# A change to a kernel

A Trainium2 kernel in raw Bass for eight cores. Each change is traced through the code before it is run; then its result is given, and at the end why.

## The inputs

From the reference program:

~~~python
kernel_name = 'mk_seq_postln_d1_jaxref_4096_a620c1'
def setup_inputs(seed: int = 0):
    np.random.seed(seed)
    _w = jnp.asarray
    def _L0_attn_setup():
        import jax, jax.numpy as jnp
        import numpy as np
        from jax import lax
        BLOCK_LEN = 128
        NEG_INF = -1000000000.0
        key = jax.random.key(seed)
        ks = jax.random.split(key, 8)
        N, L, Dm = (2, 8192, 4096)
        W, H, dh = (1024, 16, 64)
        s = lambda fan: 1.0 / np.sqrt(fan)
        return {'inputs': jax.random.normal(ks[0], (N, L, Dm), jnp.float32), 'conv_w': jax.random.normal(ks[1], (3, Dm, 3 * W), jnp.float32) * s(3 * Dm), 'conv_b': jnp.zeros((3 * W,), jnp.float32), 'wq': jax.random.normal(ks[2], (W, H, dh), jnp.float32) * s(W), 'bq': jnp.zeros((H, dh), jnp.float32), 'wk': jax.random.normal(ks[3], (W, H, dh), jnp.float32) * s(W), 'bk': jnp.zeros((H, dh), jnp.float32), 'wv': jax.random.normal(ks[4], (W, H, dh), jnp.float32) * s(W), 'bv': jnp.zeros((H, dh), jnp.float32), 'wo': jax.random.normal(ks[5], (H, dh, W), jnp.float32) * s(H * dh), 'bo': jnp.zeros((W,), jnp.float32), 'proj_w': jax.random.normal(ks[6], (W, Dm), jnp.float32) * s(W), 'proj_b': jnp.zeros((Dm,), jnp.float32)}
    _L0_attn_in = _L0_attn_setup()
    def _L0_ffn_setup():
        import jax, jax.numpy as jnp
        import numpy as np
        B, L, H, Dh, M = (4, 2048, 16, 256, 1024)
        D = H * Dh
        key = jax.random.key(seed)
        kx, ku, kd, kp = jax.random.split(key, 4)
        x = jax.random.normal(kx, (B, L, D), dtype=jnp.float32)
        up = jax.random.normal(ku, (H, Dh, M), dtype=jnp.float32)
        down = jax.random.normal(kd, (H, M, Dh), dtype=jnp.float32)
        perm = jax.random.permutation(kp, D)
        return {'x': x, 'up': up, 'down': down, 'perm': perm}
    _L0_ffn_in = _L0_ffn_setup()
    _d = {
        "L0_attn_inputs": _L0_attn_in["inputs"],
        "L0_attn_conv_w": _L0_attn_in["conv_w"],
        "L0_attn_conv_b": _L0_attn_in["conv_b"],
        "L0_attn_wq": _L0_attn_in["wq"],
        "L0_attn_bq": _L0_attn_in["bq"],
        "L0_attn_wk": _L0_attn_in["wk"],
        "L0_attn_bk": _L0_attn_in["bk"],
        "L0_attn_wv": _L0_attn_in["wv"],
        "L0_attn_bv": _L0_attn_in["bv"],
        "L0_attn_wo": _L0_attn_in["wo"],
        "L0_attn_bo": _L0_attn_in["bo"],
        "L0_attn_proj_w": _L0_attn_in["proj_w"],
        "L0_attn_proj_b": _L0_attn_in["proj_b"],
        "L0_ffn_up": _L0_ffn_in["up"],
        "L0_ffn_down": _L0_ffn_in["down"],
        "L0_ffn_perm": _L0_ffn_in["perm"],
    }
    _x0 = _d["L0_attn_inputs"]
    _d["L0_attn_inputs"] = jax.random.normal(jax.random.fold_in(jax.random.key(seed), 1), (1, 8192, 4096), dtype=_x0.dtype)
    del _x0
    return _d
~~~

## The kernel

This version passes the check below. Lines that stand in the diff are not repeated here, as marked.

~~~python
import numpy as np
import ml_dtypes
import concourse.bass as bass
import concourse.mybir as mybir
from contextlib import ExitStack
from concourse.bass_utils import run_bass_kernel_spmd
F32 = mybir.dt.float32
BF16 = mybir.dt.bfloat16
I32 = mybir.dt.int32
AF = mybir.ActivationFunctionType
ALU = mybir.AluOpType
AX = mybir.AxisListType
NCORE = 8
T = 1024
D = 4096
W = 1024
H = 16
CO = 3072
NB = 8
NG = 8
GROUPS = ([(c, g) for g in range(NG) for c in (0, 1)]
          + [(c, g) for c in range(2, 23) for g in range(NG)]
          + [(23, g) for g in (4, 5, 6, 7, 1, 2, 3, 0)])
LAST = {c: max(i for i, cg in enumerate(GROUPS) if cg[0] == c) for c in range(24)}
TAIL = len(GROUPS) - NG
EVAC0 = {LAST[c] + 2: c for c in range(23)}
EVAC1 = {LAST[c] + (3 if c else 2): c for c in range(23)}
SEMS = ['cset', 'ck', 'xst0', 'xst1', 'xst2', 'xst3', 'xst4',
        'wst0', 'wst1', 'wst2', 'wld',
        'dve_v', 'dve_t', 'dve_u', 'act_u', 'pe_u', 'act_a', 'dve_ev',
        'dve_const', 'dve_khz',
        'pe_qkv', 'act_qkv',
# ... lines 33 to 50 stand in the diff
    if hf and h < RELOAD:
        owner = H - 1 - (RELOAD - 1 - h)
        return WSLOT[owner % NW], (3 if owner >= NW else 2)
    return WSLOT[h % NW], (2 if h >= NW else 1)
def bf(t, o32, *shape):
    n = int(np.prod(shape))
    ap = t[:, o32:o32 + n // 2].bitcast(BF16)
    return fold(ap, shape)
def f32(t, o32, *shape):
    n = int(np.prod(shape))
    return fold(t[:, o32:o32 + n], shape)
def fold(ap, shape):
    if len(shape) == 1:
        return ap
    names = [f"d{i}" for i in range(len(shape))]
    return ap.rearrange("p (" + " ".join(names) + ") -> p " + " ".join(names),
                        **{n: s for n, s in zip(names, shape)})
class Mem:
    def __init__(self, nc, ent):
        self.nc = nc
        self.dram(nc)
        sb = lambda n, s, d: ent(nc.sbuf_tensor(n, s, d))
        self.c_ident = sb("c_ident", [128, 128], BF16)
        self.c_mask = sb("c_mask", [128, 128], BF16)
        self.c_perm = sb("c_perm", [128, 32], I32)
        self.c_convb = sb("c_convb", [128, 24], F32)
        self.c_bq = sb("c_bq", [128, 8], F32)
        self.c_bqs = sb("c_bqs", [128, 8], F32)
        self.c_bk = sb("c_bk", [128, 8], F32)
        self.c_bv = sb("c_bv", [128, 8], F32)
# ... lines 81 to 87 stand in the diff
        AR = sb("AR", [128, 52256], F32)
        AR1 = AR[:, 0:16384]
        AR2 = AR[:, 16384:32768]
        AR3 = AR[:, 32768:45056]
        SC = AR[:, 45056:49152]
        SC2 = AR[:, 49152:50720]
        self.PS = ent(nc.psum_tensor("PS", [128, 8, 512], F32))
        self.V = bf(AR, 0, 32, 4, 512)
        self.xstage5 = f32(AR, 32768, 5, 2, 2, 513)
        self.wstage = f32(AR, 45056, 3, 3, 512)
        self.U = bf(AR, 49664, 2, 4, 4, 128)
        self.Uf = bf(AR, 49664, 2, 4, 512)
        self.tsum = f32(AR, 51712, 512)
        self.half = sb("half", [128, 512], F32)[:, :]
        self.qh = bf(AR1, 0, 8, 1024)
        self.khLz = f32(AR1, 4096, 4096)
        self.khHz = f32(AR1, 8192, 4096)
        self.khL = bf(AR1, 4096, 8, 1024)
        self.khH = bf(AR1, 8192, 8, 1024)
        self.vh = bf(AR1, 12288, 8, 1024)
        self.R = f32(AR, 0, NR, 2, 512)
        self.Wring = bf(AR, 24576, NW, 4096)
        self.Wup = bf(AR, 24576, NW, 2, 2, 1024)[:, :, 0, :, :]
# ... lines 111 to 123 stand in the diff
        self.pw = bf(AR2, 0, 4, 8, 1024)
        self.qkv = bf(AR3, 0, 24, 1024)
# ... lines 126 to 145 stand in the diff
        self.d_wk = ein("wk", [W, W], F32)
        self.d_wv = ein("wv", [W, W], F32)
        self.d_bq = ein("bq", [128, 8], F32)
        self.d_bk = ein("bk", [128, 8], F32)
# ... lines 150 to 170 stand in the diff
           + [('k', m, tt) for m in range(8) for tt in range(2)]
           + [('v', b, mh) for b in range(NB) for mh in range(2)])
def tensor_prog(t, M, S):
    for i, (c, g) in enumerate(GROUPS):
        t.wait_ge(S['act_u'], i + 1)
        t.wait_ge(S['dve_u'], i + 1)
        if c < 2:
            t.wait_ge(S['dve_v'], 2 * g + 2)
        elif i == 0 or GROUPS[i - 1][0] != c:
            t.wait_ge(S['dve_ev'], 2 * (c - 1))
        for k in range(4):
            for j, u in enumerate((0, 2, 3, 1)):
                mm = t.matmul(M.bank((c % 2) * 4 + j), M.U[:, i % 2, u, k, :],
                              M.V[:, g * 4 + k, j, :],
                              start=(i % 8 == 0 and k == 0) if c > 1 else (g == 0 and k == 0),
                              stop=(i == LAST[c] and k == 3))
        mm.then_inc(S['pe_u'], 1)
    for i, (kind, a, b) in enumerate(QKV_SEQ):
        if i == 0:
            t.wait_ge(S['wld'], 16)
            t.wait_ge(S['dve_ev'], 46)
        if i == 16:
            t.wait_ge(S['wld'], 32)
        if i == 32:
            t.wait_ge(S['wld'], 48)
            t.wait_ge(S['dve_ev'], 48)
        if i >= 2:
            t.wait_ge(S['act_qkv'], i - 1)
        for k in range(8):
            if kind == 'q':
                l, r = M.wq[:, k, a * 128:(a + 1) * 128], M.qkv[:, k, b * 512:(b + 1) * 512]
            elif kind == 'k':
                l, r = M.wk[:, k, a * 128:(a + 1) * 128], M.qkv[:, 8 + k, b * 512:(b + 1) * 512]
            else:
                l, r = M.qkv[:, 16 + k, a * 128:(a + 1) * 128], M.wv[:, k, b * 512:(b + 1) * 512]
            mm = t.matmul(M.bank(i % 2), l, r, start=(k == 0), stop=(k == 7))
        mm.then_inc(S['pe_qkv'], 1)
    def scores(it):
        b, hg, pr = it // 2, it % 2, it % 2
        sc8 = M.scores(pr).rearrange("p (j n) -> p j n", j=8)
        if it >= 2:
            t.wait_ge(S['act_exp'], it - 1)
        for hl in range(8):
            h = hg * 8 + hl
            kh = M.khH if h % 2 else M.khL
            t.matmul(sc8[:, hl, :], M.qh[:, h // 2, b * 128:(b + 1) * 128],
                     kh[:, h // 2, b * 128:(b + 1) * 128],
                     start=(hl % 4 == 0), stop=False)
        for hl in range(8):
            mm = t.matmul(sc8[:, hl, :], M.c_ident[:, :], M.c_mask[:, :],
                          start=False, stop=(hl % 4 == 3))
# ... lines 222 to 232 stand in the diff
        for hl in range(8):
            mm = t.transpose(M.ptbank[pr][:, hl * 128:(hl + 1) * 128],
# ... lines 235 to 243 stand in the diff
            mm = t.matmul(ob[off:off + 64, hl // 2, :],
                          M.vh[:, b, h * 64:(h + 1) * 64], M.pT4[:, pr, hl, :],
# ... lines 246 to 251 stand in the diff
        for kc in range(8):
            mm = t.matmul(M.PS[:, 1, mo:mo + 1], M.wo[:, kc, mo * 128:(mo + 1) * 128],
                          M.c_bvb[:, kc:kc + 1], start=(kc == 0), stop=(kc == 7))
    mm.then_inc(S['pe_bvwo'], 1)
    for i in range(16):
        m, tt = i // 2, i % 2
        if i == 0:
            t.wait_ge(S['dve_bvwo'], 1)
        if i >= 2:
            t.wait_ge(S['act_wo'], i - 1)
        for c in range(8):
            mm = t.matmul(M.bank(i % 2), M.wo[:, c, m * 128:(m + 1) * 128],
                          M.o[:, c, tt * 512:(tt + 1) * 512],
                          start=(c == 0), stop=(c == 7))
        mm.then_inc(S['pe_wo'], 1)
    def fin_mean(k, bank):
        t.wait_ge(S['act_fq'], k + 1)
        t.matmul(M.bank(bank), M.c_onesf[0:64, :], M.half[0:64, :],
                 start=True, stop=True).then_inc(S['pe_fm'], 1)
    def fin_sq(k, bank):
        if bank == 7:
            t.wait_ge(S['dve_f'], 4 * k + 1)
        t.matmul(M.bank(bank), M.c_onesf[64:128, :], M.half[64:128, :],
                 start=True, stop=True).then_inc(S['pe_fe'], 1)
    def colsums(s, q, first, last):
        for j in range(2):
            t.matmul(M.PS[0:64, 6, :], M.c_ones[:, :], s[:, j, :],
                     start=(first and j == 0), stop=(last and j == 1))
        for j in range(2):
            mm = t.matmul(M.PS[64:128, 6, :], M.c_ones[:, :], q[:, j, :],
                          start=(first and j == 0), stop=(last and j == 1),
                          tile_position=(0, 64))
        return mm
    def stats(p):
        t.wait_ge(S['act_sq'], p + 1)
        if p == 16:
            t.wait_ge(S['act_fq'], 1)
# ... lines 289 to 299 stand in the diff
            mm = t.matmul(M.bank(i % 4), M.pw[:, n // 8, k, (n % 8) * 128:(n % 8 + 1) * 128],
                          M.ao[:, k, hf * 512:(hf + 1) * 512],
                          start=(k == 0), stop=(k == 7))
        mm.then_inc(S['pe_pj'], 1)
        if i % 2 and i >= 5:
            stats((i - 5) // 2)
        if i == 39:
            fin_mean(0, 4)
            fin_sq(0, 5)
    def up(n):
        slot, load = wslot(n)
        t.wait_ge(S[f'wl{slot}'], 16 * load)
        t.wait_ge(S['dve_yp'], n + 1)
        if n == 0:
            t.wait_ge(S['dve_s1'], 64)
        for mp in range(4):
            turn = 4 * n + mp
            if turn >= 2:
                t.wait_ge(S['act_g'], turn - 1)
            for m in range(2):
                col = (2 * mp + m) * 128
                for kc in range(2):
                    mm = t.matmul(M.bank(2 * (turn % 2) + m),
                                  M.Wup[:, slot, kc, col:col + 128], M.yp[:, n % 4, kc, :],
                                  start=(kc == 0), stop=(kc == 1))
            mm.then_inc(S['pe_up'], 1)
    def down(n):
        slot, _ = wslot(n)
        t.wait_ge(S['act_g'], 4 * n + 4)
        if n == 0:
            t.wait_ge(S['dve_f'], 3)
        else:
            t.wait_ge(S['dve_s2'], n)
        for dh in range(2):
            for mc in range(8):
                mm = t.matmul(M.bank(4 + dh), M.Wdn[:, slot, mc, dh * 128:(dh + 1) * 128],
                              M.hid[:, n % 2, mc, :], start=(mc == 0), stop=(mc == 7))
        mm.then_inc(S['pe_dn'], 1)
    def stats2(n):
        t.wait_ge(S['act_c'], n + 1)
        if n % 16 == 0:
            t.wait_ge(S['act_fq'], 2 + n // 16)
        colsums(M.sstat[:, 0, :, :], M.sstat[:, 1, :, :],
                n % 16 == 0, n % 16 == 15).then_inc(S['pe_s2'], 1)
    up(0)
    stats(30)
    stats(31)
    for n in range(NT):
        if n + 1 < NT:
            up(n + 1)
        if n == 1:
            fin_sq(1, 7)
        if n == 17:
            fin_mean(2, 7)
        down(n)
        if n == 0:
            fin_mean(1, 7)
        if n == 17:
            fin_sq(2, 7)
        if n >= 1:
            stats2(n - 1)
    stats2(NT - 1)
    t.wait_ge(S['act_g'], 4 * NT)
# ... lines 363 to 369 stand in the diff
    wst = [S[f'wst{n}'] for n in range(3)]
    def inputs(xg):
        v.wait_ge(xst[xg % 5], 16 * (xg // 5 + 1))
        e, o = M.xstage5[:, xg % 5, :, 0, :], M.xstage5[:, xg % 5, :, 1, :]
        e0, e1, o0, o1 = e[:, :, 0:512], e[:, :, 1:513], o[:, :, 0:512], o[:, :, 1:513]
        out = M.V[:, 2 * xg:2 * xg + 2, :, :]
        v.tensor_sub(out[:, :, 0, :], e0, e1)
        v.tensor_add(out[:, :, 1, :], o0, e1)
        v.tensor_sub(out[:, :, 2, :], e1, o0)
        v.tensor_sub(out[:, :, 3, :], o1, o0).then_inc(S['dve_v'], 1)
    nt = 0
    gathered = M.qkv.rearrange("p c (b r n) -> p c b r n", b=8, r=2)
    def half_out(c, sign, r, last_u):
        nonlocal nt
        ps = [M.bank((c % 2) * 4 + j) for j in range(4)]
        v.wait_ge(S['act_a'], c + 1)
        v.wait_ge(S['dve_u'], last_u)
        v.wait_ge(S['dve_ev'], 2 * c + r)
        v.scalar_tensor_tensor(M.tsum, ps[2], sign, M.half,
                               ALU.mult, ALU.add).then_inc(S['dve_t'], 1)
        nt += 1
        v.wait_ge(S['dve_t'], nt)
        v.tensor_add(gathered[:, c, :, r, :],
                     M.tsum.rearrange("p (b n) -> p b n", b=8),
                     ps[3 if r else 0].rearrange("p (b n) -> p b n", b=8)
                     ).then_inc(S['dve_ev'], 1)
    for i, (c, g) in enumerate(GROUPS):
        if c == 0:
            inputs(2 * g)
        if c == 1:
            inputs(2 * g + 1)
        w = M.wstage[:, i % 3, :, :]
        v.wait_ge(wst[i % 3], 16 * (i // 3 + 1))
        if i:
            v.wait_ge(S['dve_u'], i)
        n_out = sum(e < i for e in EVAC0) + sum(e < i for e in EVAC1)
        if n_out:
            v.wait_ge(S['dve_ev'], n_out)
        v.tensor_add(M.tsum, w[:, 0, :], w[:, 1, :]).then_inc(S['dve_t'], 1)
        nt += 1
        if i >= 2:
            v.wait_ge(S['pe_u'], i - 1)
        v.wait_ge(S['dve_t'], nt)
        v.tensor_add(M.Uf[:, i % 2, 2, :], M.tsum, w[:, 2, :])
        v.tensor_sub(M.Uf[:, i % 2, 3, :], M.tsum, w[:, 2, :]).then_inc(S['dve_u'], 1)
        if i in EVAC0:
            half_out(EVAC0[i], 0.5, 0, i + 1)
        if i in EVAC1:
            half_out(EVAC1[i], -0.5, 1, i + 1)
    v.wait_ge(S['pe_u'], TAIL + 5)
    v.memset(M.khLz[64:128, :], 0).then_inc(S['dve_khz'], 1)
    v.wait_ge(S['pe_u'], TAIL + 6)
    v.memset(M.khHz[0:64, :], 0).then_inc(S['dve_khz'], 1)
    half_out(23, 0.5, 0, len(GROUPS))
    half_out(23, -0.5, 1, len(GROUPS))
    def row_max(it):
        v.wait_ge(S['pe_sc'], it + 1)
        v.reduce_max(M.nmx[:, it % 2:it % 2 + 1], M.scores(it % 2), axis=AX.X,
                     negate=True).then_inc(S['dve_red'], 1)
    row_max(0)
    for it in range(16):
        pr = it % 2
        v.wait_ge(S['act_exp'], it + 1)
        if it:
            v.wait_ge(S['dve_p'], it)
        v.reduce_sum(M.ssum8, M.p[:, pr, :, :], axis=AX.X).then_inc(S['dve_soft'], 1)
        v.wait_ge(S['dve_soft'], 2 * it + 1)
        v.reciprocal(M.rec8, M.ssum8).then_inc(S['dve_soft'], 1)
        v.wait_ge(S['dve_soft'], 2 * it + 2)
        v.tensor_mul(M.p[:, pr, :, :], M.p[:, pr, :, :],
                     M.rec8.unsqueeze(2).broadcast_to([128, 8, 128])).then_inc(S['dve_p'], 1)
        if it < 15:
            row_max(it + 1)
        v.wait_ge(S['pe_tp'], it + 1)
        if it >= 2:
            v.wait_ge(S['pe_o'], it - 1)
        v.tensor_copy(M.pT2[:, pr, :].bitcast(I32),
                      M.ptbank[pr].bitcast(I32)).then_inc(S['dve_pt'], 1)
    v.wait_ge(S['pe_bvwo'], 1)
    v.scalar_tensor_tensor(M.c_bvwo[:, :], M.PS[:, 1, 0:8], 1.0, M.c_bo[:, :],
                           ALU.mult, ALU.add).then_inc(S['dve_bvwo'], 1)
    two = lambda ap: ap.unsqueeze(1).broadcast_to([128, 2, 512])
    def fin(k, bank_m, bank_e):
        mean, rstd = M.mean[:, k % 2, :], M.rstd[:, k % 2, :]
        v.wait_ge(S['pe_fm'], k + 1)
        v.tensor_copy(mean, M.bank(bank_m)).then_inc(S['dve_f'], 1)
        v.wait_ge(S['dve_f'], 4 * k + 1)
        v.tensor_mul(rstd, mean, mean).then_inc(S['dve_f'], 1)
        v.wait_ge(S['pe_fe'], k + 1)
        v.wait_ge(S['dve_f'], 4 * k + 2)
        v.tensor_sub(rstd, M.bank(bank_e), rstd).then_inc(S['dve_f'], 1)
    def fin_rstd(k):
        rstd = M.rstd[:, k % 2, :]
        v.wait_ge(S['act_sd'], k + 1)
        v.reciprocal(rstd, rstd).then_inc(S['dve_f'], 1)
# ... lines 465 to 471 stand in the diff
        v.tensor_mul(r, r, two(M.rstd[:, hf, :])).then_inc(S['dve_n'], 1)
        if n >= 4:
            v.wait_ge(S['pe_up'], 4 * (n - 3))
        v.wait_ge(S['dve_n'], 2 * n + 2)
        v.tensor_copy(M.yp[:, n % 4, :, :], r).then_inc(S['dve_yp'], 1)
    def add(n):
        r = M.R[:, n % NR, :, :]
        v.wait_ge(S['pe_dn'], n + 1)
        v.wait_ge(S['dve_yp'], n + 1)
        v.tensor_add(r, M.PS[:, 4:6, :], r).then_inc(S['dve_s2'], 1)
    def lnout(u):
        hf = u // 16
        r = M.R[:, u % NR, :, :]
        v.wait_ge(S['act_c'], u + 1)
        v.wait_ge(S['dve_s2'], u + 1)
        v.wait_ge(S['dve_f'], 4 * (2 + hf) + 4)
        v.tensor_sub(r, r, two(M.mean[:, hf, :])).then_inc(S['dve_lt'], 1)
        v.wait_ge(S['dve_lt'], u + 1)
        v.tensor_mul(r, r, two(M.rstd[:, hf, :])).then_inc(S['dve_lo'], 1)
# ... lines 491 to 502 stand in the diff
        if i == 46:
            fin_rstd(0)
        if i in (50, 54, 58):
            norm((i - 50) // 4)
    for n in range(NT):
        if n == 17:
            fin(2, 7, 7)
        add(n)
        if n == 0:
            fin(1, 7, 7)
        if n == 3:
            fin_rstd(1)
        if n == 18:
            fin_rstd(2)
        if n + 3 < NT:
            norm(n + 3)
        if n >= 19:
            lnout(n - 19)
    lnout(13)
    lnout(14)
    lnout(15)
    fin(3, 0, 1)
    fin_rstd(3)
    for u in range(16, NT):
        lnout(u)
def scalar_prog(s, M, S):
    wst = [S[f'wst{n}'] for n in range(3)]
    def half(c):
        s.wait_ge(S['pe_u'], LAST[c] + 1)
        if c >= 1:
            s.wait_ge(S['dve_ev'], 2 * c)
        s.activation(M.half, M.bank((c % 2) * 4 + 1), AF.Identity,
                     bias=M.c_convb[:, c:c + 1], scale=0.5).then_inc(S['act_a'], 1)
    for i, (c, g) in enumerate(GROUPS):
        s.wait_ge(wst[i % 3], 16 * (i // 3 + 1))
# ... lines 538 to 544 stand in the diff
            half(EVAC0[i])
    half(23)
    s.wait_ge(S['dve_const'], 2)
    for i, (kind, a, b) in enumerate(QKV_SEQ):
        bk, cols = M.bank(i % 2), slice(b * 512, (b + 1) * 512)
        s.wait_ge(S['pe_qkv'], i + 1)
        if kind == 'q':
            op = s.activation(M.qh[:, a, cols], bk, AF.Identity,
                              bias=M.c_bqs[:, a:a + 1], scale=0.125)
        elif kind == 'k':
            s.activation(M.khL[0:64, a, cols], bk[0:64, :], AF.Identity,
                         bias=M.c_bk[0:64, a:a + 1])
            op = s.activation(M.khH[64:128, a, cols], bk[64:128, :], AF.Identity,
                              bias=M.c_bk[64:128, a:a + 1])
        else:
            op = s.activation(M.vh[:, a, cols], bk, AF.Identity)
        op.then_inc(S['act_qkv'], 1)
    def exp(it):
        s.wait_ge(S['dve_red'], it + 1)
        if it >= 2:
# ... lines 565 to 578 stand in the diff
        s.wait_ge(S['pe_wo'], i + 1)
        s.activation(M.ao[:, m, tt * 512:(tt + 1) * 512], M.bank(i % 2),
                     AF.Identity, bias=M.c_bvwo[:, m:m + 1]).then_inc(S['act_wo'], 1)
    def fin_copy(k):
        if k < 2:
            s.wait_ge(S['pe_st'], 16 * (k + 1))
        else:
            s.wait_ge(S['pe_s2'], 16 * (k - 1))
        if k >= 1:
            s.wait_ge(S['pe_fe'], k)
        s.activation(M.half, M.bank(6), AF.Identity,
                     scale=1.0 / (64 * D)).then_inc(S['act_fq'], 1)
    def fin_sqrt(k):
        rstd = M.rstd[:, k % 2, :]
        s.wait_ge(S['dve_f'], 4 * k + 3)
        s.activation(rstd, rstd, AF.Sqrt, bias=M.c_eps[:, :]).then_inc(S['act_sd'], 1)
    for p in range(32):
# ... lines 596 to 603 stand in the diff
        if p == 21:
            fin_sqrt(0)
    def gelu(n):
        for mp in range(4):
            s.wait_ge(S['pe_up'], 4 * n + mp + 1)
            if n >= 2:
                s.wait_ge(S['pe_dn'], n - 1)
            s.activation(M.hid[:, n % 2, 2 * mp:2 * mp + 2, :],
                         M.PS[:, 2 * (mp % 2):2 * (mp % 2) + 2, :],
                         AF.Gelu).then_inc(S['act_g'], 1)
    gelu(0)
    fin_copy(1)
    gelu(1)
    for n in range(NT):
        if n == 16:
            fin_copy(2)
        if n + 2 < NT:
            gelu(n + 2)
        if n == 1:
            fin_sqrt(1)
        if n == 17:
            fin_sqrt(2)
        s.wait_ge(S['dve_s2'], n + 1)
        if n >= 1:
            s.wait_ge(S['pe_s2'], n)
        s.activation(M.sstat[:, 0, :, :], M.R[:, n % NR, :, :], AF.Identity)
        s.activation(M.sstat[:, 1, :, :], M.R[:, n % NR, :, :],
                     AF.Square).then_inc(S['act_c'], 1)
    fin_copy(3)
    fin_sqrt(3)
def gpsimd_prog(g, M, S):
    g.memset(M.c_ones[:, :], 1.0).then_inc(S['cset'], 1)
    g.memset(M.c_onesf[:, :], 1.0).then_inc(S['cset'], 1)
# ... lines 637 to 644 stand in the diff
        g.wait_ge(S['pe_u'], TAIL + 1 + n)
        if n:
            g.wait_ge(S['wld'], 16 * n)
        g.dma_start(dst, wmat(src)).then_inc(S['wld'], 16)
# ... lines 649 to 670 stand in the diff
        if u >= 8:
            g.wait_ge(S[f'sct{u % 8}'], 32 * (u // 8))
        for j in range(2):
            g.indirect_dma_start(
                M.out[hf][:, :],
                bass.IndirectOffsetOnAxis(ap=M.c_perm[:, 2 * h + j:2 * h + j + 1], axis=0),
# ... lines 677 to 704 stand in the diff
        scatter(u)
    for n in range(8):
        g.wait_ge(S[f'sct{n}'], 32 * 4)
def sync_prog(y, M, S):
    xst = [S[f'xst{n}'] for n in range(5)]
    wst = [S[f'wst{n}'] for n in range(3)]
    def inputs(xg):
        if xg >= 5:
            y.wait_ge(S['dve_v'], xg - 4)
        y.dma_start(M.xstage5[:, xg % 5, :, :, :], M.xeo[xg, :, :, :, :]).then_inc(xst[xg % 5], 16)
    for i, (c, g) in enumerate(GROUPS):
        if c < 2:
            inputs(2 * g + c)
        if i >= 3:
# ... lines 719 to 740 stand in the diff
    M = Mem(nc, es.enter_context)
    S = {n: es.enter_context(nc.semaphore(n)) for n in SEMS}
    with nc.Block() as block:
        @block.tensor
        def _(t):
            tensor_prog(t, M, S)
        @block.vector
        def _(v):
            vector_prog(v, M, S)
        @block.scalar
        def _(s):
            scalar_prog(s, M, S)
        @block.gpsimd
        def _(g):
            gpsimd_prog(g, M, S)
        @block.sync
        def _(y):
            sync_prog(y, M, S)
    return nc
def kernel(**inputs):
    x = np.ascontiguousarray(
        np.asarray(inputs["L0_attn_inputs"], np.float32).reshape(8192, D))
    gpad = np.zeros((8320, D), np.float32)
    gpad[1:8193] = x
    tok = np.arange(T).reshape(NB, 64, 2).transpose(0, 2, 1).reshape(-1)
    order = tok[:128]
    causal = order[:, None] >= order[None, :]
    mask = np.where(causal, np.float32(0.0), np.float32(-1e9))
    ident = np.eye(128, dtype=ml_dtypes.bfloat16)
    def get(n, *shape):
        return np.asarray(inputs["L0_" + n], np.float32).reshape(*shape)
    def cols(n, c):
        return np.ascontiguousarray(get(n, c, 128).T)
    common = {
        "conv_w": np.ascontiguousarray(
            get("attn_conv_w", 3, NG, 4, 128, 24, 128)[[0, 2, 1]]
            .transpose(4, 1, 3, 0, 2, 5)).reshape(24, NG, 128, 3, 512),
        "conv_b": cols("attn_conv_b", 24),
        "wq": np.ascontiguousarray(get("attn_wq", W, W)),
        "wk": np.ascontiguousarray(get("attn_wk", W, W)),
        "wv": np.ascontiguousarray(get("attn_wv", W, W)),
        "bq": cols("attn_bq", 8),
        "bk": cols("attn_bk", 8),
# ... lines 784 to 792 stand in the diff
            axis=2)),
        "perm": np.ascontiguousarray(np.asarray(inputs["L0_ffn_perm"], np.int32).reshape(32, 128).T),
        "mask": mask.astype(ml_dtypes.bfloat16),
        "ident": ident,
    }
    in_maps = []
    for c in range(NCORE):
# ... lines 800 to 807 stand in the diff
    full = np.empty((8192, D), np.float32)
    for c in range(NCORE):
        for n in range(2):
            full[c * T + tok[n * 512:(n + 1) * 512]] = res.results[c][f"out{n}"].T
    return full.reshape(1, 8192, D)
~~~

## The check

Each version is built for the chip and then run in the instruction-level simulator with its race detector on. The run must end, and the outputs must be finite and agree with the reference within bounds. A version can fail by a data race, a semaphore race, a deadlock, NaN or inf, wrong values, a read of memory that it has not written, or a refusal by the build. The simulator fills memory that was never written with NaN and refuses most reads of bytes that still belong to an earlier tile.

## Change 1, to the kernel above

~~~diff
--- before.py
+++ after.py
@@ -33,18 +33,18 @@
         'pe_sc', 'dve_red', 'act_exp', 'dve_soft', 'dve_p', 'pe_tp', 'dve_pt',
         'pe_o', 'act_o',
         'pe_bvwo', 'dve_bvwo', 'pe_wo', 'act_wo',
-        'pw0', 'pw1', 'pw2', 'pw3', 'xs0', 'xs1', 'xs2', 'yst0', 'yst1', 'yst2',
+        'pwg0', 'pwg1', 'pwg2', 'pe_pw', 'act_pw', 'xs0', 'xs1', 'xs2', 'yst0', 'yst1', 'yst2',
         'pe_pj', 'dve_s1', 'act_sq', 'pe_st',
         'act_fq', 'pe_fm', 'pe_fe', 'dve_f', 'act_sd',
         'dve_n', 'dve_yp', 'pe_up', 'act_g', 'pe_dn', 'dve_s2', 'act_c', 'pe_s2',
         'dve_lo', 'dve_lt']
-SEMS += [f'wl{n}' for n in range(9)] + [f'gat{n}' for n in range(8)]
+SEMS += [f'wl{n}' for n in range(9)] + [f'yl{n}' for n in range(8)]
 SEMS += [f'sct{n}' for n in range(8)]
 TASKS = [(h, 0) for h in range(H)] + [(h, 1) for h in range(H - 1, -1, -1)]
 NT = len(TASKS)
 NR = 24
 NW = 9
-WSLOT = (4, 5, 8, 0, 1, 2, 3, 6, 7)
+WSLOT = (8, 0, 1, 2, 3, 6, 7, 4, 5)
 RELOAD = H - NW
 def wslot(t):
     h, hf = TASKS[t]
@@ -81,7 +81,6 @@
         self.c_bvb = sb("c_bvb", [128, 8], BF16)
         self.c_bvwo = sb("c_bvwo", [128, 8], F32)
         self.c_bo = sb("c_bo", [128, 8], F32)
-        self.c_projb = sb("c_projb", [128, 32], F32)
         self.c_ones = sb("c_ones", [128, 64], BF16)
         self.c_onesf = sb("c_onesf", [128, 128], F32)
         self.c_eps = sb("c_eps", [128, 1], F32)
@@ -111,13 +110,13 @@
         self.Wdn = bf(AR, 24576, NW, 2, 8, 256)[:, :, 1, :, :]
         self.yp = bf(AR, 43008, 4, 2, 512)
         self.hid = bf(AR, 45056, 2, 8, 512)
-        self.mean = f32(AR, 49152, 2, 512)
-        self.rstd = f32(AR, 50176, 2, 512)
-        self.sstat = bf(AR, 51200, 2, 2, 512)
-        self.xstage = f32(AR, 45056, 3, 2, 512)
-        self.s1 = f32(AR, 10240, 3, 2, 512)
-        self.s1bf = bf(AR, 13312, 2, 2, 512)
-        self.sqbf = bf(AR, 14336, 2, 2, 512)
+        self.mean = f32(AR, 49168, 2, 512)
+        self.rstd = f32(AR, 50192, 2, 512)
+        self.sstat = bf(AR, 51216, 2, 2, 512)
+        self.xstage = f32(AR, 45056, 3, 2, 513)
+        self.s1 = f32(AR, 32768, 3, 2, 512)
+        self.s1bf = bf(AR, 48144, 2, 2, 512)
+        self.sqbf = bf(AR, 51216, 2, 2, 512)
         self.wq = bf(AR2, 0, 8, 1024)
         self.wk = bf(AR2, 4096, 8, 1024)
         self.wv = bf(AR2, 8192, 8, 1024)
@@ -126,20 +125,22 @@
         self.o = bf(AR3, 0, 8, 1024)
         self.ao = bf(AR3, 4096, 8, 1024)
         self.wo = bf(AR3, 8192, 8, 1024)
-        self.p = bf(AR, 48128, 2, 8, 128)
+        self.p = bf(AR, 48144, 2, 8, 128)
+        self.pwstage = bf(AR, 50720, 3, 1024)
         self.pT4 = bf(SC2, 512, 2, 8, 128)
         self.pT2 = bf(SC2, 512, 2, 1024)
         self.nmx = f32(SC2, 1536, 8)
         self.ssum8 = f32(SC2, 1544, 8)
         self.rec8 = f32(SC2, 1552, 8)
         self.flat = self.PS[:, :, :].rearrange("p b n -> p (b n)")
+        self.pwbank = self.PS[:, 6, :].bitcast(BF16)
         self.ptbank = [self.PS[:, 4, :].bitcast(BF16),
                        self.PS[:, 7, :].bitcast(BF16)]
     def dram(self, nc):
         def ein(n, s, d):
             return nc.dram_tensor(n, s, d, kind="ExternalInput")
         self.xeo = ein("xeo", [16, 128, 2, 2, 513], F32)
-        self.xT = ein("xT", [2, 16, 128, 2, 512], F32)
+        self.xT = [ein(f"xT{n}", [D, 513], F32) for n in range(2)]
         self.conv_w = ein("conv_w", [24, NG, 128, 3, 512], F32)
         self.conv_b = ein("conv_b", [128, 24], F32)
         self.d_wq = ein("wq", [W, W], F32)
@@ -150,21 +151,18 @@
         self.d_bv = ein("bv", [128, 8], F32)
         self.d_wo = ein("wo", [W, W], F32)
         self.d_bo = ein("bo", [128, 8], F32)
-        self.d_pw = ein("proj_w", [4, 128, 8, 1024], F32)
-        self.d_pb = ein("proj_b", [128, 32], F32)
+        self.d_pw = ein("proj_w", [D, W], F32)
         self.d_ffn = ein("ffn", [H, 128, 4096], F32)
         self.d_perm = ein("perm", [128, 32], I32)
         self.d_mask = ein("mask", [128, 128], BF16)
         self.d_ident = ein("ident", [128, 128], BF16)
         self.out = [nc.dram_tensor(f"out{n}", [D, 512], F32, kind="ExternalOutput")
                     for n in range(2)]
-        self.y = [nc.dram_tensor(f"y{n}", [D, 512], F32, kind="Internal")
-                  for n in range(2)]
-        self.y_r = [t.ap().rearrange("(c p) n -> p c n", p=128) for t in self.y]
+        self.y = nc.dram_tensor("y", [H, 128, 2, 512], F32, kind="Internal")
     def bank(self, b):
         return self.PS[:, b, :]
-    def obank(self, pr):
-        return self.PS[:, 6 if pr else 5, :].rearrange("p (j n) -> p j n", j=4)
+    def obank(self):
+        return self.PS[:, 5, :].rearrange("p (j n) -> p j n", j=4)
     def scores(self, pr):
         return self.flat[:, pr * 1024:(pr + 1) * 1024]
 QKV_SEQ = ([('q', m, tt) for m in range(8) for tt in range(2)]
@@ -222,11 +220,20 @@
         mm.then_inc(S['pe_sc'], 1)
     t.wait_ge(S['act_qkv'], 48)
     t.wait_ge(S['dve_khz'], 2)
+    def project(n):
+        t.wait_ge(S[f'pwg{n % 3}'], 16 * (n // 3 + 1))
+        if n:
+            t.wait_ge(S['act_pw'], n)
+        for k in range(8):
+            mm = t.transpose(M.pwbank[:, k * 128:(k + 1) * 128],
+                             M.pwstage[:, n % 3, k * 128:(k + 1) * 128], M.c_ident[:, :])
+        mm.then_inc(S['pe_pw'], 1)
     scores(0)
     for it in range(16):
         b, hg, pr = it // 2, it % 2, it % 2
         if it < 15:
             scores(it + 1)
+        project(2 * it)
         t.wait_ge(S['dve_p'], it + 1)
         if it >= 2:
             t.wait_ge(S['dve_pt'], it - 1)
@@ -235,9 +242,9 @@
                              M.p[:, pr, hl, :], M.c_ident[:, :])
         mm.then_inc(S['pe_tp'], 1)
         t.wait_ge(S['dve_pt'], it + 1)
-        if it >= 2:
-            t.wait_ge(S['act_o'], it - 1)
-        ob = M.obank(pr)
+        if it >= 1:
+            t.wait_ge(S['act_o'], it)
+        ob = M.obank()
         for hl in range(8):
             h = hg * 8 + hl
             off = (h % 2) * 64
@@ -246,6 +253,7 @@
                           start=True, stop=True,
                           tile_position=(0, 64) if h % 2 else None)
         mm.then_inc(S['pe_o'], 1)
+        project(2 * it + 1)
     t.wait_ge(S['act_o'], 16)
     t.wait_ge(S['wld'], 64)
     for mo in range(8):
@@ -289,11 +297,10 @@
         colsums(M.s1bf[:, p % 2, :, :], M.sqbf[:, p % 2, :, :],
                 p % 16 == 0, p % 16 == 15).then_inc(S['pe_st'], 1)
     t.wait_ge(S['act_wo'], 16)
+    t.wait_ge(S['act_pw'], 32)
     t.wait_ge(S['cset'], 3)
     for i in range(64):
         hf, n = i // 32, i % 32
-        if hf == 0 and n % 8 == 0:
-            t.wait_ge(S[f'pw{n // 8}'], 16)
         if i >= 4:
             t.wait_ge(S['dve_s1'], i - 3)
         for k in range(8):
@@ -363,7 +370,7 @@
     fin_mean(3, 0)
     fin_sq(3, 1)
 def vector_prog(v, M, S):
-    v.wait_ge(S['ck'], 144)
+    v.wait_ge(S['ck'], 128)
     v.tensor_scalar_mul(M.c_bqs[:, :], M.c_bq[:, :], 0.125).then_inc(S['dve_const'], 1)
     v.tensor_copy(M.c_bvb[:, :], M.c_bv[:, :]).then_inc(S['dve_const'], 1)
     xst = [S[f'xst{n}'] for n in range(5)]
@@ -465,7 +472,10 @@
     def norm(n):
         hf = n // 16
         r = M.R[:, n % NR, :, :]
-        v.wait_ge(S[f'gat{n % 8}'], 32 * (n // 8 + 1))
+        if n < 16:
+            v.wait_ge(S['dve_s1'], 2 * n + 2)
+        else:
+            v.wait_ge(S[f'yl{n % 8}'], 16 * (n // 8 - 1))
         v.wait_ge(S['dve_f'], 4 * hf + 4)
         v.tensor_sub(r, r, two(M.mean[:, hf, :])).then_inc(S['dve_n'], 1)
         v.wait_ge(S['dve_n'], 2 * n + 1)
@@ -491,12 +501,16 @@
     for i in range(64):
         p, j = i // 2, i % 2
         v.wait_ge(S['pe_pj'], i + 1)
-        v.wait_ge(S[f'xs{p % 3}'], 16 * (p // 3 + 1))
-        if j == 0 and p >= 3:
-            v.wait_ge(S[f'yst{p % 3}'], 16 * (p // 3))
-            v.wait_ge(S['act_sq'], p - 2)
-        v.scalar_tensor_tensor(M.s1[:, p % 3, j, :], M.bank(i % 4),
-                               M.c_projb[:, i % 32:i % 32 + 1], M.xstage[:, p % 3, j, :],
+        v.wait_ge(S[f'xs{p % 3}'], 32 * (p // 3 + 1))
+        if p < 16:
+            dst = M.R[:, p, j, :]
+        else:
+            dst = M.s1[:, p % 3, j, :]
+            if j == 0 and p >= 19:
+                v.wait_ge(S[f'yst{p % 3}'], 16 * ((p - 16) // 3))
+                v.wait_ge(S['act_sq'], p - 2)
+        v.scalar_tensor_tensor(dst, M.bank(i % 4), M.xstage[:, p % 3, j, 512:513],
+                               M.xstage[:, p % 3, j, 0:512],
                                ALU.add, ALU.add).then_inc(S['dve_s1'], 1)
         if i == 42:
             fin(0, 4, 5)
@@ -538,7 +552,7 @@
         if i >= 2:
             s.wait_ge(S['pe_u'], i - 1)
         if i == 0:
-            s.wait_ge(S['ck'], 144)
+            s.wait_ge(S['ck'], 128)
         s.activation(M.Uf[:, i % 2, 0:2, :], M.wstage[:, i % 3, 0:2, :],
                      AF.Identity).then_inc(S['act_u'], 1)
         if i in EVAC0:
@@ -565,14 +579,21 @@
             s.wait_ge(S['pe_tp'], it - 1)
         s.activation(M.p[:, it % 2, :, :].rearrange("p a b -> p (a b)"), M.scores(it % 2),
                      AF.Exp, bias=M.nmx[:, it % 2:it % 2 + 1]).then_inc(S['act_exp'], 1)
+    def project(n):
+        s.wait_ge(S['pe_pw'], n + 1)
+        s.activation(M.pw[:, n // 8, :, (n % 8) * 128:(n % 8 + 1) * 128],
+                     M.pwbank.rearrange("p (k n) -> p k n", k=8),
+                     AF.Identity).then_inc(S['act_pw'], 1)
     exp(0)
     for it in range(16):
-        b, hg, pr = it // 2, it % 2, it % 2
+        b, hg = it // 2, it % 2
         if it < 15:
             exp(it + 1)
+        project(2 * it)
         s.wait_ge(S['pe_o'], it + 1)
         s.activation(M.o[:, hg * 4:(hg + 1) * 4, b * 128:(b + 1) * 128],
-                     M.obank(pr), AF.Identity).then_inc(S['act_o'], 1)
+                     M.obank(), AF.Identity).then_inc(S['act_o'], 1)
+        project(2 * it + 1)
     s.wait_ge(S['dve_bvwo'], 1)
     for i in range(16):
         m, tt = i // 2, i % 2
@@ -596,8 +617,9 @@
         s.wait_ge(S['dve_s1'], 2 * p + 2)
         if p >= 2:
             s.wait_ge(S['pe_st'], p - 1)
-        s.activation(M.s1bf[:, p % 2, :, :], M.s1[:, p % 3, :, :], AF.Identity)
-        s.activation(M.sqbf[:, p % 2, :, :], M.s1[:, p % 3, :, :],
+        src = M.R[:, p, :, :] if p < 16 else M.s1[:, p % 3, :, :]
+        s.activation(M.s1bf[:, p % 2, :, :], src, AF.Identity)
+        s.activation(M.sqbf[:, p % 2, :, :], src,
                      AF.Square).then_inc(S['act_sq'], 1)
         if p == 16:
             fin_copy(0)
@@ -637,8 +659,7 @@
     g.memset(M.c_eps[:, :], 1e-5).then_inc(S['cset'], 1)
     for dst, src in [(M.c_ident, M.d_ident), (M.c_mask, M.d_mask),
                      (M.c_perm, M.d_perm), (M.c_convb, M.conv_b), (M.c_bq, M.d_bq),
-                     (M.c_bk, M.d_bk), (M.c_bv, M.d_bv), (M.c_bo, M.d_bo),
-                     (M.c_projb, M.d_pb)]:
+                     (M.c_bk, M.d_bk), (M.c_bv, M.d_bv), (M.c_bo, M.d_bo)]:
         g.dma_start(dst[:, :], src[:, :]).then_inc(S['ck'], 16)
     wmat = lambda d: d.ap().rearrange("(c p) m -> p c m", p=128)
     for n, (dst, src) in enumerate([(M.wq, M.d_wq), (M.wk, M.d_wk), (M.wv, M.d_wv)]):
@@ -649,22 +670,24 @@
     g.wait_ge(S['pe_qkv'], 48)
     g.wait_ge(S['wld'], 48)
     g.dma_start(M.wo, wmat(M.d_wo)).then_inc(S['wld'], 16)
-    for n in range(4):
-        g.dma_start(M.pw[:, n, :, :], M.d_pw[n, :, :, :]).then_inc(S[f'pw{n}'], 16)
+    rows = lambda n: bass.IndirectOffsetOnAxis(ap=M.c_perm[:, n:n + 1], axis=0)
+    def residual(p):
+        hf = p // 16
+        if p >= 3:
+            g.wait_ge(S['dve_s1'], 2 * (p - 2))
+        for j in range(2):
+            g.indirect_dma_start(M.xstage[:, p % 3, j, :], None, M.xT[hf][:, :],
+                                 rows(2 * (p % 16) + j)).then_inc(S[f'xs{p % 3}'], 16)
+    for n in range(32):
+        if n >= 3:
+            g.wait_ge(S['pe_pw'], n - 2)
+        g.indirect_dma_start(M.pwstage[:, n % 3, :], None, M.d_pw[:, :],
+                             rows(n)).then_inc(S[f'pwg{n % 3}'], 16)
+        if n >= 29:
+            residual(n - 29)
     def weights(n):
         slot, _ = wslot(n)
         g.dma_start(M.Wring[:, slot, :], M.d_ffn[TASKS[n][0], :, :]).then_inc(S[f'wl{slot}'], 16)
-    def gather(n):
-        h, hf = TASKS[n]
-        if n >= 8:
-            g.wait_ge(S['dve_yp'], n - 7)
-        if n >= NR:
-            g.wait_ge(S[f'sct{(n - NR) % 8}'], 32 * ((n - NR) // 8 + 1))
-        for j in range(2):
-            g.indirect_dma_start(
-                M.R[:, n % NR, j, :], None, M.y[hf][:, :],
-                bass.IndirectOffsetOnAxis(ap=M.c_perm[:, 2 * h + j:2 * h + j + 1], axis=0)
-            ).then_inc(S[f'gat{n % 8}'], 16)
     def scatter(u):
         h, hf = TASKS[u]
         g.wait_ge(S['dve_lo'], u + 1)
@@ -677,28 +700,26 @@
                 M.R[:, u % NR, j, :], None).then_inc(S[f'sct{u % 8}'], 16)
     g.wait_ge(S['pe_wo'], 16)
     weights(0)
-    weights(1)
-    weights(2)
+    for p in range(3, 32):
+        residual(p)
+        if p == 30:
+            g.wait_ge(S['pe_pj'], 56)
+            weights(1)
+            weights(2)
+    g.wait_ge(S['pe_pj'], 64)
+    for n in range(3, 7):
+        weights(n)
     for n in range(3):
-        g.wait_ge(S[f'yst{n}'], 16 * (6 if n == 0 else 5))
-    for n in range(8):
-        gather(n)
-    for n in range(3):
-        g.wait_ge(S[f'yst{n}'], 16 * (11 if n < 2 else 10))
-    g.wait_ge(S['pe_pj'], 64)
-    for n in range(3, 9):
-        weights(n)
-    g.wait_ge(S['pe_st'], 32)
+        g.wait_ge(S[f'yst{n}'], 16 * (6 if n == 1 else 5))
+    g.wait_ge(S['act_sq'], 32)
+    weights(7)
+    weights(8)
     for n in range(NT):
         g.wait_ge(S['pe_dn'], n + 1)
         if n + NW < H:
             weights(n + NW)
         if n >= 16 and n - 16 < RELOAD:
             weights(n + NW)
-        if n + 8 < NT and n < 16:
-            gather(n + 8)
-        if 20 <= n and n + 4 < NT:
-            gather(n + 4)
         if n >= 19:
             scatter(n - 19)
     for u in range(13, NT):
@@ -719,22 +740,18 @@
             y.wait_ge(S['act_u'], i - 2)
             y.wait_ge(S['dve_u'], i - 2)
         y.dma_start(M.wstage[:, i % 3, :, :], M.conv_w[c, g, :, :, :]).then_inc(wst[i % 3], 16)
-    def residual(p):
-        if p >= 3:
-            y.wait_ge(S['dve_s1'], 2 * (p - 2))
-        y.dma_start(M.xstage[:, p % 3, :, :],
-                    M.xT[p // 16, p % 16, :, :, :]).then_inc(S[f'xs{p % 3}'], 16)
-    y.wait_ge(S['act_u'], len(GROUPS))
-    y.wait_ge(S['dve_u'], len(GROUPS))
-    for p in range(3):
-        residual(p)
-    for p in range(32):
-        if p + 3 < 32:
-            residual(p + 3)
+    for p in range(16, 32):
         y.wait_ge(S['dve_s1'], 2 * p + 2)
-        c = 2 * (p % 16)
-        y.dma_start(M.y_r[p // 16][:, c:c + 2, :],
+        y.dma_start(M.y[p - 16, :, :, :],
                     M.s1[:, p % 3, :, :]).then_inc(S[f'yst{p % 3}'], 16)
+    y.wait_ge(S['pe_pj'], 64)
+    for n in range(3):
+        y.wait_ge(S[f'yst{n}'], 16 * (6 if n == 1 else 5))
+    for n in range(16, NT):
+        if n >= NR:
+            y.wait_ge(S[f'sct{(n - NR) % 8}'], 32 * ((n - NR) // 8 + 1))
+        y.dma_start(M.R[:, n % NR, :, :],
+                    M.y[TASKS[n][0], :, :, :]).then_inc(S[f'yl{n % 8}'], 16)
 def build_nc():
     nc = bass.Bass("TRN2", target_bir_lowering=False)
     es = ExitStack()
@@ -784,9 +801,7 @@
         "bv": cols("attn_bv", 8),
         "wo": np.ascontiguousarray(get("attn_wo", W, W)),
         "bo": cols("attn_bo", 8),
-        "proj_w": np.ascontiguousarray(
-            get("attn_proj_w", 8, 128, 4, 1024).transpose(2, 1, 0, 3)),
-        "proj_b": cols("attn_proj_b", 32),
+        "proj_w": np.ascontiguousarray(get("attn_proj_w", W, D).T),
         "ffn": np.ascontiguousarray(np.concatenate(
             [get("ffn_up", H, 2, 128, 1024).transpose(0, 2, 1, 3).reshape(H, 128, 2048),
              get("ffn_down", H, 8, 128, 256).transpose(0, 2, 1, 3).reshape(H, 128, 2048)],
@@ -800,8 +815,10 @@
         m = dict(common)
         xc = gpad[c * T:c * T + 1026].reshape(513, 2, 16, 2, 128)
         m["xeo"] = np.ascontiguousarray(xc.transpose(2, 4, 3, 1, 0))
-        xt = x[c * T + tok].reshape(2, 512, 16, 2, 128)
-        m["xT"] = np.ascontiguousarray(xt.transpose(0, 2, 4, 3, 1))
+        for n in range(2):
+            xt = x[c * T + tok[n * 512:(n + 1) * 512]].T
+            m[f"xT{n}"] = np.ascontiguousarray(
+                np.concatenate([xt, get("attn_proj_b", D, 1)], axis=1))
         in_maps.append(m)
     nc = build_nc()
     res = run_bass_kernel_spmd(nc, in_maps, core_ids=list(range(NCORE)))
~~~

### Trace

1. The hunks in order.
- SEMS: `pw0..3` and `gat*` go; `pwg0..2`, `pe_pw`, `act_pw` and `yl0..7` come. `WSLOT` is permuted.
- Mem: `c_projb` goes. `mean`, `rstd`, `sstat`, `xstage`, `s1`, `s1bf`, `sqbf` and `p` move; `pwstage` and `pwbank` (bank 6) are added.
- DRAM: `xT0/1` [D,513], `proj_w` [D,W], `y` [H,128,2,512]. `obank` is bank 5 only.
- PE: `project(n)` twice per attention trip, `act_o` wait becomes `it`, `act_pw` 32 replaces the `pw` waits.
- DVE: `ck` 128, `norm` waits, projection output into `R` for p<16, into `s1` after.
- ACT: `ck` 128, `project`, source of the squares.
- GpSimd: eight constant DMAs, row gathers, new weight order, gathers of `y` gone.
- Sync: stores of y for p 16..31, then reloads with `yl`.
- Host: transposed `proj_w`, `xT` with a bias column.

2. Layout in fp32 words of AR. `xstage` is 3*2*513 = 3078: 45056..48134. `p` and `s1bf` are both 48144..49168. `mean` is 49168..50192, `rstd` ..51216, `sstat` and `sqbf` 51216..52240. `pwstage` is 1536 words: 50720..52256, the exact end of AR. `pT4` is 49664..50688, then `nmx`, `ssum8`, `rec8` up to 50712, below `pwstage`. `s1` is 32768..35840, over `o`. Nothing leaves AR.

3. Does the first `pwstage` gather land on live `U` or `tsum` (49664..52224)? GpSimd issues it after `g.wait_ge(S['pe_qkv'], 48)`. PE reached that only past `dve_ev` 48 and all conv groups, so both buffers are dead. `c_perm` is loaded: ACT waited `ck` 128 before its first conversion, and pe_qkv follows from that. Eight DMAs of 16 give 128 exactly.

4. Gather ring. `n >= 3` waits `pe_pw` n-2, so project(n-3) has read slot n%3. PE waits `16 * (n // 3 + 1)` on `pwg{n % 3}`: n=0 gives 16, n=3 gives 32, n=31 on pwg1 gives 176, the eleventh gather. One DMA is in flight per semaphore. The gather casts F32 to BF16, issued from GpSimd; the Trainium skill's DMA page ties casting and indirect DMAs to that engine.

5. Transposes. Eight [128,128] bf16 outputs fill 1024 bf16, one 2 KiB bank, with unit step and even runs, which is where the PSUM page of the Trainium skill places each element at its own address. `pwbank` is bank 6, which `obank` no longer uses; pt banks are 4 and 7, scores 0..3. PE waits `act_pw` n before rewriting, ACT waits `pe_pw` n+1 before reading, so the bank is never shared in time. The result is w on partitions and channels on the free axis, copied to `pw[:, n//8, k, (n%8)*128...]`, the layout of the lhsT slice.

6. Is there a cycle between PE and ACT? PE at trip it: scores(it+1), project(2it), transposes, PV after `act_o` it, project(2it+1). ACT: exp(it+1), project(2it), o copy, project(2it+1). exp(it+1) needs row_max(it+1), which needs scores(it+1), issued earlier, and DVE's multiply of trip it, which needs exp(it). PE's project(2it+1) needs act_pw 2it+1, that is project(2it) on ACT, whose inputs are already issued by PE. At it=0 and it=15 the same order holds, the latter without scores. Bank 5 before PV of trip it is free after `act_o` it. No cycle.

7. `pw` overlays wq, wk, wv (16384..32768). The first ACT write follows project(0), behind all QKV matmuls on PE. At the projection, `act_pw` 32 covers every write.

8. Residual gathers 0..2 run inside attention, to 45056..48134. `wstage` is dead and `p` begins at 48144, so they are clear. For p>=3 the wait `2 * (p - 2)` equals the two consumptions of p-3. Each p adds 32 to `xs{p%3}`, matching `32 * (p // 3 + 1)`. The scalar operand `512:513` is an fp32 [128,1] with only one PSUM input.

9. Row identity. proj_w row perm[128n+r] gives output channel perm[128n+r]; the x row and the bias use the same index 2*(p%16)+j = i%32. Layer-norm sums ignore the channel order. Task n<16 is (h=n, hf=0), so `R[n]` holds exactly what the old gather fetched. `y[p-16]` holds head p-16, and the reload indexes `TASKS[n][0]`. The scatter still uses perm. Values agree.

10. Does `norm` overwrite R[p] before ACT reads it for squares? `norm` waits `dve_f` 4, which follows act_sd 1, fin, act_fq 1, pe_st 16, act_sq 16. R[0..15] are therefore read. The R[p] writes land on qh, kh and vh, whose last reads precede the projection on PE.

11. `s1`: p=16..18 need no wait, since `o` was last read before pe_pj. p=19 waits yst1 >= 16 (p=16) and act_sq 17; p=21 waits yst0 >= 16 (p=18); p=31 waits yst1 >= 80. Stores per residue: 1 has 16,19,...,31 = 6, 0 and 2 have 5, as `6 if n == 1 else 5`.

12. Weights. Slot 8 (40960..43008) is `wo`, free at pe_wo 16. Slots 0 and 1 are 24576..28672, which is pw[2]; its last read is i=55, hence pe_pj 56. Slots 2, 3, 6, 7 are pw[3] and `ao`, after pe_pj 64. Slots 4 and 5 hold `s1`, after the yst totals and act_sq 32. Could the pe_pj 56 wait starve residual(31)? i=55 needs dve_s1 52, p=25; residual(30) is already issued. It cannot.

13. `hid[1]` reaches 49152 and crosses `s1bf` at 48144. gelu(1) comes after `fin_copy(1)`, which waits pe_st 32, so stats are finished. hid[0] crosses xstage, but up(0) waits dve_s1 64. `sstat` over `sqbf` is written after dve_s2 1, after down(0), which PE issues after stats(31). `sqbf` and `rstd` over pwstage come after pe_pw 32.

14. Reloads. n=16..23 go to R slots over pw[0] and pw[1], after pe_pj 64 and all yst. n=24 waits sct0 >= 32, scatter(0). DVE runs lnout(0) at n=19 and norm(24) at n=21; GpSimd scatters at its n=19 after pe_dn 20, so no cycle. n=31 needs scatter(7), lnout at n=26, norm(31) at n=28. yl0 gets 16 from n=16, awaited by norm(16) before lnout(0), so the second increment is ordered. `16 * (n // 8 - 1)` gives 16 and 32.

15. Weighing. No fault stands. The riskiest new access is `norm` rewriting `R` in place while ACT takes squares from it, closed by `v.wait_ge(S['dve_f'], 4 * hf + 4)`; next is the weight load over `s1`, closed by the yst and `act_sq` 32 waits. What remains is the builder's treatment of a casting indirect gather. The forecast is a pass.

Verdict before the run: it passes the check (chance of passing: 88 in 100).

### Result

The version passed the check. It also gave the right result on a Trainium2 chip.

## Why change 1 passed

A near version failed with a data race:

~~~text
RaceCondition: Single-core race (core 0)
WRITE(AR) without proper synchronization with prior op READ(AR) which is Activation instruction #426, but this WRITE is only synchronized with Activation instructions through #420. The current op is SDMA packets on SWDGE queue 0 (qPoolDynamic) engines 0,1,2,3,4,5,6,7,8,9,10,11,12,13,14,15 (#115 on engine 0).
Prior Instruction I-11227 : ACT Activation out=[dt.bfloat16@AR_set+103456:[[104512, 128], [1, 1024]]] in=[dt.float32@AR_set+33792:[[52256, 128], [1, 1024]], 0, 1, 0] func=ActivationFunctionType.Square  update:S[act_sq]++1
[cut]
~~~

From that version to this one:

~~~diff
--- before.py
+++ after.py
@@ -712,4 +712,5 @@
     for n in range(3):
         g.wait_ge(S[f'yst{n}'], 16 * (6 if n == 1 else 5))
+    g.wait_ge(S['act_sq'], 32)
     weights(7)
     weights(8)
~~~

The most fragile place is the weight load over `s1`. `WSLOT` now sends `weights(7)` and `weights(8)` to ring slots 4 and 5. Slot 4 is words 32768 to 34816 of `AR`, and `s1` is 32768 to 35840.

`s1` has two readers. Sync's stores to `y` are covered by the `yst` totals. ScalarE's last reads for the statistics, those of p=29 to p=31, are covered only by `g.wait_ge(S['act_sq'], 32)`, since the Square of p=31 makes the 32nd increment. The reads up to p=28 are already ordered through VectorE, which waits `act_sq` p-2 before it refills a slot.

The near version lacks that line. Its message names a Square that reads fp32 word 33792, which is 32768+1024, `s1` slot 1. Its output at bf16 element 103456 is word 51728, slot 1 of `sqbf`. So p is odd with p%3 = 1, and p=31 is the only such pass after p=28. The load is `weights(7)`: ring slot 4 contains `s1` slot 1, while ring slot 5 begins after it, at word 34816. A store and an activation both start once `dve_s1` reaches 64, so a finished store says nothing about that activation.

The deciding rule comes from the code and the message: every reader on another queue must be ordered before a DMA overwrites the bytes, and a wait for one reader does not by itself order another on a different queue that started from the same signal. The near version's effect on a chip was not run.

In-place `norm` over `R` is held by `v.wait_ge(S['dve_f'], 4 * hf + 4)`.

The trace in hindsight. The forecast was right. Step 12, with the store counts of step 11, decided it: slots 4 and 5 hold `s1`, and the load waits for "the yst totals and act_sq 32", the very wait whose absence the near version's message exposes. Step 15 ranked this second, behind `norm` over `R`, whose chain in step 10 also recounts correctly.

The layout words, the gather counts (176 on `pwg1` at n=31), the `yst` totals 5, 6 and 5, the `pe_pj` 56 bound and the `yl` values 16 and 32 all recount. One detail of step 1 is wrong: it lists `xstage` among the views that move, but `xstage` starts at 45056 in both versions and only widens from 512 to 513 columns. Step 2 has its range right.

The result settles the open doubt of step 15: the casting indirect gather builds, and the version was right on the chip.

To carry over. When a change lets a DMA overwrite a buffer that two queues read, such as `s1` here, check that the load waits for each reader's last read; the completed store does not cover the last ScalarE activations.
